# A change to a kernel

A Trainium2 kernel in raw Bass. Each change is traced through the code before it is run; then its result is given, and at the end why.

## The kernel

This version passes the check below. Parts that the changes do not touch are left out, as marked.

~~~python
from contextlib import ExitStack
import concourse.bass as bass
from concourse import mybir
ALU = mybir.AluOpType
ACT = mybir.ActivationFunctionType
AX_X = mybir.AxisListType.X
F32 = mybir.dt.float32
BF16 = mybir.dt.bfloat16
I32 = mybir.dt.int32
I16 = mybir.dt.int16
P = 128
W_K = 12.0
EPS = 1e-12
LAYERS = 2
def ge(eng, sem, value):
    if isinstance(value, int) and value <= 0:
        return
    eng.wait_ge(sem, value)
def recommender_program(nc, items, inputs, alias, features, adj_row, adj_col, adj_val, emb,
                        w_1, w_2, glu1_w, glu1_b, glu2_w, out):
    B, L = items.shape
    N, D = emb.shape
    E = adj_row.shape[0]
    BT = B // P
    BUCKET = 256
    NB = -(-N // BUCKET)
    ROWS = NB * BUCKET
    COLS = E // P
    TAIL = E - COLS * P
    C = 8
    CA = 6
    SG = 8
    GR = -(-(COLS + 1) // (C * SG))
    R = 4
    NK = -(-(SG * C * P + NB * (R - 1)) // (R * P))
    LC = NK * R
    GC = SG * C
    H = GC // 2
    SKIP = NK // 2 + 1
    RANK = 19
    BIG = float(2 ** 23)
    KEPT = 7
    LAST = -(-(COLS + 1 - (GR - 1) * GC) // C)
    NKL = -(-(LAST * C * P + NB * (R - 1)) // (R * P)) // 2 * 2 + 1
    LCL = NKL * R
    SKIPL = NKL // 2 + 1
    FIRST = (LC - LCL) // (2 * R)
    Q = 4
    ECOLS = (GR * SG + Q) * C
    assert GR % 2 == 1 and C == 8 and NB == 49 and 1 < LAST < SG and SG % Q == 0
    assert SG * C * P + NB * (R - 1) + SKIP * R <= (P - 1) * LC and LC == 2 * (SKIP * R - 2)
    assert LAST * C * P + NB * (R - 1) + SKIPL * R <= (P - 1) * LCL and LCL == 2 * (SKIPL * R - 2)
    assert (LC - LCL) % (2 * R) == 0 and NKL < NK
    T = 24
    NT = -(-((E + GR * NB * (R - 1) + NB * (P - 1)) // P) // T) * T
    NST = NT // T
    FAR = float(2 ** 20)
    SR, PR, LEAD = 8, 4, 4
    PACE, AHEAD = 8, 12
    M = 6
    NU = -(-((E + GR * NB * (R - 1) + NB * (P - 1)) // P) // M) * M
    PER = NU // M
    assert T % M == 0 and NT - T < NU <= NT
    def tiles_of(c):
        return min(T, NU - T * c) if isinstance(c, int) else T
    FED = [len(range(u, NU, 2 * T)) for u in range(2 * T)]
    OPEN, NORMS = 5, 8
    assert NT <= N and NST % 2 == 0 and SG % Q == 0 and D == P and 0 < TAIL < P and T % SR == 0 and SR % PR == 0 and LEAD <= PR
    LOOP = 2 * min(NST // 2 - 1, L // 2, NB // 2)
    LG = 4
    NG = -(-L // LG)
    NR = 4
    NS = -(-N // 512)
    REM = N - (NS - 1) * 512
    assert 2 * NG >= NS
    TC = [T * (NST * n // 3) for n in range(4)]
    FITS = "a tile's offset is 256 times the buckets that begin at or before it, less one: 0 to ROWS - 256"
    assert T % 4 == 0 and max(TC[n + 1] - TC[n] for n in range(3)) <= 512
    with ExitStack() as ctx:
        def sb(name, shape, dt=F32):
            return ctx.enter_context(nc.sbuf_tensor(name, shape, dt))
        def sem(name):
            return ctx.enter_context(nc.semaphore(name))
        slots = nc.dram_tensor("sorted_edges", [NT * P // R, 2 * R], F32).ap()
        table1 = nc.dram_tensor("table1", [ROWS, D], F32).ap()
        combined = nc.dram_tensor("combined", [ROWS, D], F32).ap()
        acc = sb("acc", [P, ROWS])
        big = sb("big", [P, ROWS])
        ring = sb("ring", [P, 2 * L * D])
        at = [0]
        def carve(base, words, dt=F32):
            v = base[:, at[0]:at[0] + words]
            at[0] += words
            return v if dt == F32 else v.bitcast(dt)
        e_row = carve(big, ECOLS, I32)
        e_col = carve(big, ECOLS, I32)
        bkt_i = carve(big, ECOLS, I32)
        col_f = carve(big, ECOLS)
        pay = at[0]
        code = carve(big, ECOLS)
        e_val = carve(big, ECOLS)
        bkt = carve(big, ECOLS // 2, BF16)
        at_c = big[:, 0:Q * C * 2 * LC].rearrange("p (h t w n) -> p h t w n", h=Q, t=C, w=2)
        assert Q * C * 2 * LC <= 4 * ECOLS
        pays = big[:, pay:pay + 2 * ECOLS].rearrange("p (w e) -> p e w", w=2)
        block_at = carve(big, NK * P)
        iota_c = carve(big, LC * C // 2, BF16).rearrange("p (c t) -> p c t", t=C)
        hot_c = carve(big, Q * LC * C // 2, BF16).rearrange("p (h c t) -> p h c t", h=Q, t=C)
        pairs = carve(big, NB * (GC // 2 + 2) // 2, BF16).rearrange("p (b t) -> p b t", t=GC // 2 + 2)
        assert at[0] <= ROWS
        at[0] = 0
        tile_iota = carve(ring, NT)
        tile_ge = carve(ring, NT // 2, BF16)
        tally = ring[:, at[0]:at[0] + NB * GC].bitcast(BF16).rearrange("p (h b t) -> p h b t", h=2, t=GC)
        assert NB * GC <= Q * C * P
        at_p = carve(ring, Q * C * P).rearrange("p (h t n) -> p h t n", h=Q, t=C)
        begun = carve(ring, NK * P)
        blank = ring[:, at[0] - NK * P:at[0] - NK * P + 2 * NT].rearrange("p (x w) -> p x w", w=2)
        assert 2 * NT <= NK * P + GR * NB
        gofs = carve(ring, GR * NB).rearrange("p (g b) -> p g b", g=GR)
        delta = carve(ring, GR * (NB + 1)).rearrange("p (g b) -> p g b", g=GR)
        dstep = carve(ring, GR * (NB + 1)).rearrange("p (g b) -> p g b", g=GR)
        hot_b = carve(ring, NB * GC // 2, BF16).rearrange("p (b t) -> p b t", t=GC)
        assert at[0] <= 2 * L * D
        sorted_rows = big[:, 0:-(-NT // P) * 2 * P].rearrange("p (m s w) -> p m s w", w=2, s=P)
        at[0] = 0
        m_lo = carve(ring, NT)
        m_val = carve(ring, NT)
        m_col = carve(ring, NT, I32)
        m_code = ring[:, at[0] + 2 * T * D - NT:at[0] + 2 * T * D].bitcast(I32)
        assert 2 * T * D - NT >= T * D
        msg = carve(ring, 2 * T * D).rearrange("p (s d) -> p s d", d=D)
        onehot = carve(ring, SR * BUCKET).rearrange("p (s r) -> p s r", r=BUCKET)
        assert at[0] <= 2 * L * D
        at[0] = 0
        nh1 = carve(big, L * P)
        xT = carve(big, 2 * LG * P).rearrange("p (s n) -> p s n", s=2)
        ysum = carve(big, 2 * LG * P).rearrange("p (s n) -> p s n", s=2)
        nh2 = carve(big, 2 * LG * P).rearrange("p (s n) -> p s n", s=2)
        hsum = carve(big, 4 * D).rearrange("p (s d) -> p s d", s=4)
        hrow = carve(big, D)
        hsT = carve(big, P)
        bias2 = carve(big, P)
# ... lines 144 to 146 left out
        junk = carve(big, D)
        rown = carve(big, 8)
        normed = carve(big, NR * 2 * D).rearrange("p (s q d) -> p s q d", s=NR, q=2)
        assert at[0] <= ROWS
        seq = ring[:, :].rearrange("p (h l d) -> p h l d", h=2, l=L)
        stage = sb("stage", [P, 4 * 512 * 2])
        ostage = stage[:, :].rearrange("p (s n) -> p s n", s=4)
        gnr = stage[:, 0:4 * D].rearrange("p (s q d) -> p s q d", s=2, q=2)
        sqj = stage[:, 4 * D:6 * D].rearrange("p (q d) -> p q d", q=2)
        ident = sb("ident", [P, P])
        ones = sb("ones", [P, P])
        onesb = sb("onesb", [P, P], BF16)
        lower = sb("lower", [P, P], BF16)
        iota_r = sb("iota_r", [P, BUCKET])
        iota_bc = sb("iota_bc", [P, NB, GC], BF16)
        carry = sb("carry", [P, NB, GC // 2 + 2], BF16)
        iota_l = sb("iota_l", [P, L])
        gate = sb("gate", [P, 3])
        toti = sb("toti", [P, NB], I32)
        toti2 = sb("toti2", [P, NB], I32)
        tot = sb("tot", [P, NB])
        ginv2 = sb("ginv2", [P, 2 * NB])
        ntile = sb("ntile", [P, NB])
        cum = sb("cum", [P, NB])
        start = sb("start", [P, NB])
        picked = sb("picked", [P, NB])
        at[0] = 0
        counts = [carve(stage, GR * NB, dt).rearrange("p (g b) -> p g b", b=NB) for dt in (F32, I32, F32, F32)]
        gcnt, gpad_i, gpad, gcum = counts
        at[0] = 0
        lane = carve(stage, NB * GC // 2, I16).rearrange("p (b t) -> p b t", t=GC)
        summed = carve(stage, NB * (GC // 2 + 2) // 2, I16).rearrange("p (b t) -> p b t", t=GC // 2 + 2)
        block_at_l = carve(stage, NKL * P)
        assert at[0] <= 4 * 512 * 2
        block_id_l = sb("block_id_l", [P, NKL])
        lstart = sb("lstart", [P, GR, NB + 1])
        lscol = sb("lscol", [NB + 1, GR])
        dscol = sb("dscol", [NB + 1, GR])
        dsnow = sb("dsnow", [NB + 1, 1])
        block_id = sb("block_id", [P, NK])
        block_to = sb("block_to", [P, 2, NK], I32)
        iota_p = sb("iota_p", [P, P])
        moved = sb("moved", [P, 2, LC, 2])
        mlo = sb("mlo", [P, 2 * T])
        mval = sb("mval", [P, 2 * T])
        cring = sb("cring", [P, 2 * T], I32)
        startc = sb("startc", [P, 1])
        tile_off = sb("tile_off", [1, NT], I32)
        ahead = sb("ahead", [P, NB])
        first = sb("first", [P, NB])
        round_1 = sb("round_1", [P, NB])
        posf = sb("posf", [P, GC])
        round_2 = sb("round_2", [P, GC])
        place_p = sb("place_p", [P, 2, GC])
        place_c = sb("place_c", [P, 2, GC], BF16)
        idle = sb("idle", [P, Q])
        it_i = sb("it_i", [P, BT, L], I32)
        al_i = sb("al_i", [P, BT, L], I32)
        in_i = sb("in_i", [P, BT, L], I32)
        it_f = sb("it_f", [P, BT, L])
        it_n = sb("it_n", [P, BT, L])
        al_f = sb("al_f", [P, BT, L])
        mask = sb("mask", [P, BT, L])
        maskn = sb("maskn", [P, BT, L])
        mcnt = sb("mcnt", [P, BT])
        mrec = sb("mrec", [P, BT])
        sidf = sb("sidf", [P, L, BT])
        sidi = sb("sidi", [P, L, BT], I32)
        junkl = sb("junkl", [P, BT, L])
        ssq = sb("ssq", [P, 2 * NB])
        ginv = sb("ginv", [P, 2 * NB])
        w1a = sb("w1a", [D, D])
        w1b = sb("w1b", [D, D])
        w2c = sb("w2c", [D, 1])
        g1 = sb("g1", [D, D])
        g2 = sb("g2", [D, D])
        g1T = sb("g1T", [D, D])
        g2T = sb("g2T", [D, D])
        b1c = sb("b1c", [D, 1])
        erow = sb("erow", [L, D])
        eT = sb("eT", [D, L])
        posb = sb("posb", [D, L])
        bank = [ctx.enter_context(nc.psum_tensor(f"bank{i}", [P, 512], F32)) for i in range(8)]
        row_p = bank[0][:, 0:P]
        row_c = bank[1][:, 0:LC]
        def in_bank(bt, k, q):
            return bank[q + (2 * (k % 2) if bt == 0 else 0)]
        def octv(b):
            return bank[b][:, 0:NB * C].rearrange("p (b t) -> p b t", t=C)
        def group_bank(g):
            return bank[4 + 2 * (g % 2)]
        s_edge = sem("s_edge")
        s_sess = sem("s_sess")
        s_wts = sem("s_wts")
        s_cst = sem("s_cst")
        s_az = sem("s_az")
        s_blank = sem("s_blank")
        s_row = sem("s_row")
        s_lat = sem("s_lat")
        s_gate = sem("s_gate")
        s_init = sem("s_init")
        s_zero = sem("s_zero")
        s_v = sem("s_v")
        s_oh1 = sem("s_oh1")
        s_h = sem("s_h")
        s_red = sem("s_red")
        s_ls = sem("s_ls")
        s_lc = sem("s_lc")
        s_lcc = sem("s_lcc")
        s_tge = sem("s_tge")
        s_toff = sem("s_toff")
        s_oh = sem("s_oh")
        s_pre = sem("s_pre")
        s_rk = sem("s_rk")
        s_hc = sem("s_hc")
        s_hp = sem("s_hp")
        s_val = sem("s_val")
        s_valv = sem("s_valv")
        s_pm = sem("s_pm")
        s_bg = sem("s_bg")
        s_dst = sem("s_dst")
        s_to = sem("s_to")
        s_gev = sem("s_gev")
        s_sct = sem("s_sct")
        s_free = sem("s_free")
        s_mtr = sem("s_mtr")
        s_mtc = sem("s_mtc")
        s_mta = sem("s_mta")
        s_meta = sem("s_meta")
        s_meta0 = sem("s_meta0")
        s_mr = sem("s_mr")
        s_mrdy = sem("s_mrdy")
        s_iota = sem("s_iota")
        s_g = [sem(f"s_g{u}") for u in range(2 * T)]
        s_S = sem("s_S")
        s_mm = [sem(f"s_mm{m}") for m in range(M)]
        s_acc = [sem(f"s_acc{m}") for m in range(M)]
        s_t1 = sem("s_t1")
        s_t1a = sem("s_t1a")
        s_t1v = sem("s_t1v")
        s_t1w = sem("s_t1w")
        s_eld = sem("s_eld")
        s_fld = sem("s_fld")
        s_fz = sem("s_fz")
        s_ec = sem("s_ec")
        s_eT = sem("s_eT")
        s_ea = sem("s_ea")
        s_t2 = sem("s_t2")
        s_g2r = sem("s_g2r")
        s_ssq = sem("s_ssq")
        s_cmb = sem("s_cmb")
        s_cw = sem("s_cw")
        s_wT = sem("s_wT")
        s_wTc = sem("s_wTc")
        s_pos = sem("s_pos")
        s_posc = sem("s_posc")
        s_sqv = sem("s_sqv")
        s_nrm = sem("s_nrm")
        s_gi = sem("s_gi")
        s_gn = sem("s_gn")
        s_gnT = sem("s_gnT")
        s_gnc = sem("s_gnc")
        s_sid = sem("s_sid")
        s_sq = s_g[0:2 * NG]
        s_x = sem("s_x")
        s_xc = sem("s_xc")
        s_hs = sem("s_hs")
        s_hT = sem("s_hT")
        s_z = sem("s_z")
        s_th = sem("s_th")
        s_hsc = sem("s_hsc")
# ... lines 318 to 334 left out
        GRP = 7
# ... lines 336 to 391 left out
        def _(pool):
# ... lines 393 to 395 left out
            pool.memset(ones[:, :], 1.0).then_inc(s_cst, 1)
            pool.memset(ident[:, :], 0.0).then_inc(s_cst, 1)
            pool.wait_ge(s_cst, 4)
            pool.affine_select(out=ident[:, :], in_=ident[:, :], compare_op=ALU.not_equal, fill=1.0, base=0,
                               pattern=[[-1, P]], channel_multiplier=1).then_inc(s_cst, 1)
            pool.affine_select(out=lower[:, :], in_=onesb[:, :], compare_op=ALU.is_gt, fill=0.0, base=0,
# ... lines 402 to 411 left out
            pool.iota(block_id[:, :], [[1, NK]], base=-SKIP, channel_multiplier=NK,
                      allow_small_or_imprecise_dtypes=True).then_inc(s_cst, 1)
            pool.iota(iota_r[:, :], [[1, BUCKET]], base=0, channel_multiplier=0,
                      allow_small_or_imprecise_dtypes=True).then_inc(s_cst, 1)
            pool.iota(iota_l[:, :], [[1, L]], base=0, channel_multiplier=0,
                      allow_small_or_imprecise_dtypes=True).then_inc(s_cst, 1)
            pool.wait_ge(s_cst, 11)
            pool.memset(block_id[0:1, 0:SKIP], FAR).then_inc(s_cst, 1)
            pool.iota(blank[:, :, 0:1], [[BUCKET, NT], [0, 1]], base=0, channel_multiplier=0,
                      allow_small_or_imprecise_dtypes=True).then_inc(s_blank, 1)
            pool.memset(blank[:, :, 1:2], 0.0).then_inc(s_blank, 1)
            def opened(n, waits):
                pool.wait_ge(s_gate, n + 1)
                for s, v in waits:
                    ge(pool, s, v)
                pool.tensor_tensor(gate[:, 0:1], gate[:, 1:2], gate[:, 1:2], ALU.add).then_inc(s_gate, 1)
            def scatter(g, h, blocks=NK, skip=0):
                opened(g, [(s_gev, g + 3), (s_to, g + 2)])
                for k in range(blocks):
                    pool.indirect_dma_start(slots, bass.IndirectOffsetOnAxis(block_to[:, h, k:k + 1], 0),
                                            moved[:, h, (skip + k) * R:(skip + k + 1) * R, :].rearrange("p r w -> p (r w)"), None,
                                            bounds_check=NT * P // R - 1, oob_is_err=False).then_inc(s_sct, 16)
                pool.wait_ge(s_free, g + 3)
                pool.wait_ge(s_sct, 16 * (NK * g + blocks))
                pool.tensor_tensor(gate[:, 2:3], gate[:, 1:2], gate[:, 1:2], ALU.add).then_inc(s_free, 1)
# ... lines 437 to 449 left out
            def gather_step(layer, source, c, h):
                pool.wait_ge(s_mr, NST * layer + c + 1)
                for u in range(tiles_of(c)):
                    s = h * T + u
                    if u % PACE == 0:
                        done = NU * layer + T * c + u - AHEAD
                        if done > 0:
                            pool.wait_ge(s_mm[(done - 1) % M], (done - 1) // M + 1)
                    pool.indirect_dma_start(msg[:, s, :], None, source,
                                            bass.IndirectOffsetOnAxis(cring[:, s:s + 1], 0)).then_inc(s_g[s], 16)
            for layer, source in enumerate((emb, table1)):
# ... lines 461 to 481 left out
        def _(act):
# ... lines 483 to 502 left out
            def evacuate(g, h):
                act.wait_ge(s_free, g + 2)
                act.copy(moved[:, h, :, :].rearrange("p c w -> p w c"),
                         group_bank(h)[:, 0:2 * LC].rearrange("p (w c) -> p w c", w=2)).then_inc(s_gev, 1)
# ... lines 507 to 527 left out
            def fetch(layer, c, h):
                ge(act, s_mm[M - 1], PER * layer + T // M * (c - 1))
                act.copy(mlo[:, h * T:(h + 1) * T], m_lo[:, bass.ds(c * T, T)])
                act.copy(mval[:, h * T:(h + 1) * T], m_val[:, bass.ds(c * T, T)])
                act.copy(cring[:, h * T:(h + 1) * T], m_col[:, bass.ds(c * T, T)]).then_inc(s_mr, 1)
            act.wait_ge(s_to, GR + 1)
            act.activation(acc[:, :], ones[:, 0:1].broadcast_to([P, ROWS]), ACT.Copy, scale=0.0).then_inc(s_az, 1)
            act.copy(bank[7][:, 0:BUCKET], iota_r[:, :]).then_inc(s_iota, 1)
            for m in range(-(-NT // P)):
                w = min(P, NT - P * m)
# ... lines 538 to 555 left out
            def emb_rows(c, h):
                act.wait_ge(s_eT, c + 1)
                act.copy(idle[:, h:h + 1], ones[:, 0:1])
                act.copy(gnr[:, h, :, :], big_rows[:, bass.ds(2 * c, 2), :]).then_inc(s_ec, 1)
            with act.Fori(0, LOOP // 2) as i:
                for h in range(2):
# ... lines 562 to 588 left out
            def tanh_step(bt, k):
                m, w = NG * bt + k, min(LG, L - LG * k)
                act.wait_ge(s_z, m + 1)
                ge(act, s_y, NG * (bt - 1) + k + 1)
                for j in range(w):
                    l = LG * k + j
                    last = act.activation(nh1[:, l * P:(l + 1) * P], in_bank(bt, k, 1)[:, j * P:(j + 1) * P],
                                          ACT.Tanh, bias=posb[:, L - 1 - l:L - l])
                last.then_inc(s_th, 1)
            def read_in(bt, k):
                if bt >= BT:
                    return
                m, w = NG * bt + k, min(LG, L - LG * k)
                if k < NG:
                    act.wait_ge(s_x, m + 1)
                    ge(act, s_z, m - 1)
                    act.copy(xT[:, m % 2, 0:w * P], in_bank(bt, k, 0)[:, 0:w * P]).then_inc(s_xc, 1)
                if k:
                    tanh_step(bt, k - 1)
# ... lines 608 to 628 left out
        def _(dve):
# ... lines 630 to 636 left out
            def link(ins):
                chain[0] += 1
                ins.then_inc(s_v, 1)
                dve.wait_ge(s_v, chain[0])
            dve.wait_ge(s_edge, 96)
            dve.wait_ge(s_init, 4)
            link(dve.tensor_single_scalar(bkt_i, e_row, BUCKET.bit_length() - 1, ALU.arith_shift_right))
            link(dve.tensor_copy(bkt, bkt_i))
            dve.wait_ge(s_cst, 2)
            def hot_buckets(g):
                dve.tensor_tensor(hot_b[:, :, :], iota_bc[:, :, :],
                                  bkt[:, bass.ds(g * GC, GC)].unsqueeze(1).broadcast_to([P, NB, GC]),
                                  ALU.is_equal).then_inc(s_oh, 1)
            def count_group(g):
                dve.tensor_tensor(kept[:, g, :, :] if g < KEPT else tally[:, g % 2, :, :], iota_bc[:, :, :],
                                  bkt[:, g * GC:(g + 1) * GC].unsqueeze(1).broadcast_to([P, NB, GC]),
                                  ALU.is_equal).then_inc(s_oh1, 1)
# ... lines 654 to 685 left out
            dve.tensor_tensor(dstep[:, :, 1:NB + 1], delta[:, :, 1:NB + 1], delta[:, :, 0:NB], ALU.subtract).then_inc(s_ls, 1)
            link(dve.tensor_tensor_reduce(picked[0:NB, :], start[0:NB, :], ident[0:NB, 0:NB], 1.0, 0.0,
                                          ALU.mult, ALU.add, startc[0:NB, :]))
            dve.tensor_scalar(tile_ge[0:NB, :], tile_iota[0:NB, :], startc[0:NB, 0:1], None, ALU.is_ge).then_inc(s_tge, 1)
            link(dve.tensor_single_scalar(bkt_i, e_row, BUCKET - 1, ALU.bitwise_and))
            link(dve.tensor_scalar(col_f, e_col, 0.0, float(N - 1), ALU.max, ALU.min))
            link(dve.scalar_tensor_tensor(code, col_f, float(BUCKET), bkt_i, ALU.mult, ALU.add))
            link(dve.scalar_tensor_tensor(code, bkt, 0.0, code, ALU.is_ge, ALU.mult))
            dve.wait_ge(s_lc, 1)
# ... lines 695 to 697 left out
            for n in range(3):
                a, b = TC[n], TC[n + 1]
                dve.tensor_scalar(tile_off[0:1, a:b], bank[5 + n][0:1, 0:b - a], -1.0, float(BUCKET),
                                  ALU.add, ALU.mult).then_inc(s_toff, 1)
            def hot_columns(g, s, h):
                n, r = SG * g + s, s % Q
                dve.wait_ge(s_val, CA * n + CA)
                dve.tensor_tensor(hot_c[:, r, :, :], row_c.unsqueeze(2).broadcast_to([P, LC, C]),
                                  place_c[:, h, s * C:(s + 1) * C].unsqueeze(1).broadcast_to([P, LC, C]),
                                  ALU.is_equal).then_inc(s_hc, 1)
            def hot_partitions(g, s, h):
                n, r = SG * g + s, s % Q
                dve.wait_ge(s_pm, n + 1)
                dve.tensor_tensor(at_p[:, r, :, :], row_p.unsqueeze(1).broadcast_to([P, C, P]),
                                  place_p[:, h, s * C:(s + 1) * C].unsqueeze(2).broadcast_to([P, C, P]),
                                  ALU.is_equal).then_inc(s_hp, 1)
            def last_columns(g, s):
                n, r = SG * g + s, s % Q
                dve.wait_ge(s_hc, n + 1)
                dve.tensor_tensor(at_c[:, r, CA:C, :, :],
                                  hot_c[:, r, :, CA:C].rearrange("p n t -> p t n").unsqueeze(2).broadcast_to([P, C - CA, 2, LC]),
                                  pays[:, bass.ds(n * C + CA, C - CA), :].unsqueeze(3).broadcast_to([P, C - CA, 2, LC]),
                                  ALU.mult).then_inc(s_valv, 1)
            def edges_before(g):
                dve.wait_ge(s_pre, g + 1)
                dve.tensor_reduce(ahead[:, :], octv(5), AX_X, ALU.add).then_inc(s_rk, 1)
            def first_places(g):
                dve.wait_ge(s_rk, RANK * g + 1)
                dve.scalar_tensor_tensor(first[:, :], ahead[:, :], 1.0,
                                         lstart[:, bass.ds(g, 1), 0:NB].rearrange("p o b -> p (o b)"),
                                         ALU.add, ALU.add).then_inc(s_rk, 1)
            def first_rounded(g):
                dve.wait_ge(s_rk, RANK * g + 2)
                dve.tensor_scalar(round_1[:, :], first[:, :], 1.0 / P, BIG, ALU.mult, ALU.add).then_inc(s_rk, 1)
            def first_high(g):
                dve.wait_ge(s_rk, RANK * g + 3)
                dve.tensor_scalar(pairs[:, :, 0:1], round_1[:, :].unsqueeze(2), BIG, None, ALU.subtract).then_inc(s_rk, 1)
            def first_low(g):
                dve.wait_ge(s_rk, RANK * g + 4)
                dve.scalar_tensor_tensor(pairs[:, :, 1:2], pairs[:, :, 0:1], -float(P), first[:, :].unsqueeze(2),
                                         ALU.mult, ALU.add).then_inc(s_rk, 1)
            def pair_counts(g, hot):
                dve.tensor_tensor(pairs[:, :, 2:H + 2], hot[:, :, 0:H], hot[:, :, H:GC], ALU.add).then_inc(s_rk, 1)
            def lane_scan(g):
                dve.wait_ge(s_rk, RANK * g + 6)
                dve.tensor_tensor_scan(summed[:, :, :].rearrange("p b t -> p (b t)"),
                                       carry[:, :, :].rearrange("p b t -> p (b t)"),
                                       pairs[:, :, :].rearrange("p b t -> p (b t)"), 0.0, ALU.mult, ALU.add
                                       ).then_inc(s_rk, 1)
            def second_of_pair(g, hot):
                dve.wait_ge(s_rk, RANK * g + 7)
                dve.tensor_tensor(lane[:, :, H:GC], summed[:, :, 2:H + 2], hot[:, :, H:GC], ALU.mult).then_inc(s_rk, 1)
            def first_of_pair(g, hot):
                dve.tensor_tensor(lane[:, :, 0:H], summed[:, :, 2:H + 2], hot[:, :, H:GC], ALU.subtract).then_inc(s_rk, 1)
            def own_bucket(g, hot):
                dve.wait_ge(s_rk, RANK * g + 9)
                dve.tensor_tensor(lane[:, :, 0:H], lane[:, :, 0:H], hot[:, :, 0:H], ALU.mult).then_inc(s_rk, 1)
            def fold(g, step):
                rows = (49, 25, 13, 7, 4, 2, 1)
                half, skip = rows[step] // 2, rows[step + 1]
                dve.wait_ge(s_rk, RANK * g + 10 + step)
                if skip > 1:
                    last = dve.tensor_tensor(lane[:, 0:half, :], lane[:, 0:half, :],
                                             lane[:, skip:skip + half, :], ALU.add)
                else:
                    last = dve.tensor_tensor(posf[:, :], lane[:, 0, :], lane[:, 1, :], ALU.add)
                last.then_inc(s_rk, 1)
            def place_rounded(g, width):
                dve.wait_ge(s_rk, RANK * g + 16)
                dve.tensor_scalar(round_2[:, :], posf[:, :], (1.0 / width) * (1.0 + 2.0 ** -16), BIG, ALU.mult, ALU.add
                                  ).then_inc(s_rk, 1)
            def place_partition(g, h):
                dve.wait_ge(s_rk, RANK * g + 17)
                dve.tensor_scalar(place_p[:, h, :], round_2[:, :], BIG, None, ALU.subtract).then_inc(s_rk, 1)
            def place_column(g, h, width):
                dve.wait_ge(s_rk, RANK * g + 18)
                dve.scalar_tensor_tensor(place_c[:, h, :], place_p[:, h, :], -float(width), posf[:, :],
                                         ALU.mult, ALU.add).then_inc(s_rk, 1)
            def begun_buckets(g, grid, blocks):
                dve.tensor_copy(dsnow[:, :], dscol[:, bass.ds(g, 1)])
                dve.tensor_scalar(begun[0:NB + 1, 0:blocks * P], grid[0:NB + 1, :], lscol[:, bass.ds(g, 1)], None,
                                  ALU.is_ge).then_inc(s_bg, 1)
            def targets(g, h, number, blocks):
                dve.wait_ge(s_dst, g + 2)
                dve.wait_ge(s_free, g + 2)
                dve.tensor_tensor(block_to[:, h, 0:blocks], bank[7][:, 0:blocks], number[:, :], ALU.add).then_inc(s_to, 1)
# ... lines 784 to 820 left out
                    elif s == 4:
                        pair_counts(g + 1, hot)
                        lane_scan(g + 1)
                    elif s == 5:
                        fold(g + 1, 1)
                    elif s == 6:
                        fold(g + 1, 4)
                    elif s == 7:
                        place_partition(g + 1, 1 - h)
                        place_column(g + 1, 1 - h, width)
            dve.wait_ge(s_lcc, 1)
            dve.tensor_copy(row_c, iota_c[:, :, 0]).then_inc(s_row, 1)
            dve.wait_ge(s_row, 2)
            dve.sem_inc(s_val, Q * CA)
            edges_before(0)
            first_places(0)
            first_rounded(0)
            first_high(0)
            first_low(0)
            pair_counts(0, kept[:, 0])
            lane_scan(0)
            second_of_pair(0, kept[:, 0])
            first_of_pair(0, kept[:, 0])
            own_bucket(0, kept[:, 0])
            for step in range(6):
                fold(0, step)
            place_rounded(0, LC)
            place_partition(0, 0)
            place_column(0, 0, LC)
            for g in range(KEPT - 1):
                sort_group(g, g % 2, LC, kept[:, g + 1])
            with dve.Fori(KEPT // 2, GR // 2 - 1) as i:
                for h in range(2):
                    sort_group(2 * i + h, h)
            sort_group(GR - 3, 0)
            sort_group(GR - 2, 1, LCL)
            dve.wait_ge(s_lat, 3)
            dve.wait_ge(s_rk, RANK * GR)
            for s in range(LAST):
                hot_columns(GR - 1, s, 0)
                hot_partitions(GR - 1, s, 0)
                last_columns(GR - 1, s)
                if s == 0:
                    targets(GR - 2, 1, block_id, NK)
                    begun_buckets(GR - 1, block_at_l, NKL)
            targets(GR - 1, 0, block_id_l, NKL)
            def decode(a, b, n):
                dve.wait_ge(s_mtc, n)
                dve.tensor_single_scalar(m_col[:, a:b], m_code[:, a:b], BUCKET.bit_length() - 1, ALU.arith_shift_right)
                link(dve.tensor_single_scalar(m_code[:, a:b], m_code[:, a:b], BUCKET - 1, ALU.bitwise_and))
                dve.tensor_copy(m_lo[:, a:b], m_code[:, a:b]).then_inc(s_mrdy, 1)
            for m in range(-(-NT // P)):
                w = min(P, NT - P * m)
                dve.wait_ge(s_mtr, m + 1)
                dve.tensor_copy(m_code[:, m * P:m * P + w], bank[m % 2][:, 0:w]).then_inc(s_mtc, 1)
                if m == 0:
                    decode(0, T, 1)
            decode(T, NT, -(-NT // P))
            def one_hot(layer, it, u):
                dve.wait_ge(s_g[u], 16 * (FED[u] * layer + it + 1))
                dve.tensor_scalar(onehot[:, u % SR, :], bank[7][:, 0:BUCKET], mlo[:, u:u + 1], mval[:, u:u + 1],
                                  ALU.is_equal, ALU.mult).then_inc(s_S, 1)
            def session_inputs():
                dve.wait_ge(s_sess, 48)
                dve.tensor_copy(al_f[:, :, :], al_i[:, :, :])
                link(dve.tensor_copy(it_f[:, :, :], it_i[:, :, :]))
                link(dve.tensor_scalar(it_n[:, :, :], it_f[:, :, :], 0.0, float(N), ALU.is_lt, ALU.mult))
                link(dve.tensor_tensor(it_f[:, :, :], it_f[:, :, :], it_n[:, :, :], ALU.add))
                link(dve.tensor_scalar(it_n[:, :, :], it_f[:, :, :], 0.0, float(N - 1), ALU.max, ALU.min))
                link(dve.tensor_scalar(mask[:, :, :], in_i[:, :, :], 0.0, None, ALU.not_equal))
                link(dve.tensor_reduce(mcnt[:, :], mask[:, :, :], AX_X, ALU.add))
                link(dve.reciprocal(mrec[:, :], mcnt[:, :]))
                for bt in range(BT):
                    link(dve.tensor_scalar(maskn[:, bt, :], mask[:, bt, :], mrec[:, bt:bt + 1], None, ALU.mult))
            def session_rows(l, v):
                dve.wait_ge(s_v, v + l)
                for bt in range(BT):
                    last = dve.scalar_tensor_tensor(junkl[:, bt, :], iota_l[:, :], al_f[:, bt, bass.ds(l, 1)],
                                                    it_n[:, bt, :], ALU.is_equal, ALU.mult,
                                                    accum_out=sidf[:, bass.ds(l, 1), bt])
                last.then_inc(s_v, 1)
            def add_embeddings(c, h):
                dve.wait_ge(s_eT, c + 3)
                dve.wait_ge(s_acc[M - 1], PER + T // M * (c + 1) + 1)
                dve.tensor_tensor(acc[:, bass.ds(2 * D * c, 2 * D)], acc[:, bass.ds(2 * D * c, 2 * D)],
                                  bank[5 + h][:, 0:2 * D], ALU.add).then_inc(s_ea, 1)
            def turns(layer, it, n):
                return it * (2 * T // M) + (PER * layer + n)
            def round_step(layer, c, it, h, last=False):
                _, offs = nc.values_load_multi_w_load_instructions(
                    tile_off[:, bass.ds(c * T, T)], engines=[mybir.EngineType.DVE],
                    min_val=0, max_val=ROWS - BUCKET, skip_runtime_bounds_check_because=FITS)
                for u in range(tiles_of(c)):
                    s = h * T + u
                    before = (s - 1) % M
                    off = offs[u]
                    if layer and u == 0:
                        dve.wait_ge(s_ea, c + 2 if not isinstance(c, int) else min(c, NB) + 2)
                    dve.wait_ge(s_acc[before], turns(layer, it, (s - 1) // M + 1 + (before == M - 1)))
                    add = dve.tensor_tensor(acc[:, bass.ds(off, BUCKET)], acc[:, bass.ds(off, BUCKET)],
                                            bank[u % PR][:, 0:BUCKET], ALU.add)
                    add._wait_ge(s_mm[s % M], dve.lower_val(turns(layer, it, s // M + 1)))
                    add.then_inc(s_acc[s % M], 1)
                    if not last or u + LEAD < tiles_of(c):
                        one_hot(layer, it + (1 if h == 1 and u + LEAD >= T else 0), (h * T + u + LEAD) % (2 * T))
                if layer == 0 and not (isinstance(c, int) and c >= L):
                    session_rows(c, v1)
                if layer == 1 and not (isinstance(c, int) and c >= NB):
                    add_embeddings(c, h)
            dve.sem_inc(s_acc[M - 1], 1)
            dve.wait_ge(s_az, 3)
            dve.wait_ge(s_iota, 1)
            for layer in range(LAYERS):
                for u in range(LEAD):
                    one_hot(layer, 0, u)
                if layer == 0:
                    session_inputs()
                    v1 = chain[0]
                else:
                    dve.sem_inc(s_ea, 2)
                with dve.Fori(0, LOOP // 2) as i:
                    for h in range(2):
                        round_step(layer, 2 * i + h, i, h)
                for c in range(LOOP, NST):
                    round_step(layer, c, c // 2, c % 2, last=(c == NST - 1))
                if layer == 0:
                    chain[0] += L
                    dve.wait_ge(s_v, chain[0])
                    dve.tensor_copy(sidi[:, :, :], sidf[:, :, :]).then_inc(s_sid, 1)
                    for g in range(1, NB, 2):
                        dve.wait_ge(s_t1, g + 1)
                        dve.tensor_copy(big[:, 2 * D * g:2 * D * (g + 1)], bank[g % 4][:, 0:2 * D]).then_inc(s_t1v, 1)
                    dve.wait_ge(s_t1w, 16 * (NB // GRP))
                    dve.memset(big_rows[:, emb_full, :], 0.0).then_inc(s_fz, 1)
            dve.wait_ge(s_fld, 32)
            dve.wait_ge(s_mm[M - 1], LAYERS * PER)
            for g in range(NB):
                cols = slice(2 * D * g, 2 * D * (g + 1))
                dve.wait_ge(s_g2r, g + 1)
                dve.scalar_tensor_tensor(ring[:, cols], acc[:, cols], 1.0 / (LAYERS + 1), big[:, cols],
                                         ALU.mult, ALU.add).then_inc(s_cmb, 1)
            v2 = chain[0]
            dve.wait_ge(s_cmb, NB)
            for n in range(2 * (NB // 2)):
                g = 2 * (n // 2) + 1
                cols = slice((2 * g + n % 2) * D, (2 * g + n % 2 + 1) * D)
                ge(dve, s_v, v2 + n - 3)
                last = dve.tensor_tensor_reduce(hsum[:, n % 4, :], acc[:, cols], acc[:, cols],
                                                1.0 / (LAYERS + 1) ** 2, 0.0, ALU.mult, ALU.add,
                                                ssq[:, 2 * g + n % 2:2 * g + n % 2 + 1]).then_inc(s_v, 1)
                chain[0] += 1
            dve.wait_ge(s_v, chain[0])
            dve.sem_inc(s_sqv, 1)
            dve.wait_ge(s_nrm, 1)
            dve.tensor_scalar(ginv[:, :], ginv[:, :], EPS, None, ALU.max).then_inc(s_gi, 1)
            dve.wait_ge(s_gi, 1)
            dve.reciprocal(ginv[:, :], ginv[:, :]).then_inc(s_gi, 1)
            dve.wait_ge(s_gi, 2)
            dve.tensor_scalar(ginv2[:, :], ginv[:, :], 1.0 / (LAYERS + 1), None, ALU.mult).then_inc(s_gi, 1)
            for g in range(NB):
                dve.wait_ge(s_gnT, g + 1)
                dve.tensor_copy(acc[:, 2 * D * g:2 * D * (g + 1)], bank[5 + g % 2][:, 0:2 * D]).then_inc(s_gnc, 1)
            dve.wait_ge(s_cw, 16 * (NB // GRP))
            def read_in(bt, k):
                if bt >= BT or k == NG:
                    return
                dve.wait_ge(s_sq[bt % 2 * NG + k], 16 * (LAYERS * FED[bt % 2 * NG + k] + min(LG, L - LG * k) * (bt // 2 + 1)))
                dve.wait_ge(s_v, chain[0])
                for l in range(LG * k, min(L, LG * k + LG)):
                    if l >= 2:
                        dve.wait_ge(s_v, h_at[l - 2])
                        last = dve.scalar_tensor_tensor(hsum[:, l % 4, :], seq[:, bt % 2, l, :],
                                                        maskn[:, bt, l:l + 1], hsum[:, (l - 2) % 4, :],
                                                        ALU.mult, ALU.add)
                    else:
                        last = dve.tensor_scalar(hsum[:, l, :], seq[:, bt % 2, l, :], maskn[:, bt, l:l + 1],
                                                 None, ALU.mult)
                    last.then_inc(s_v, 1)
                    chain[0] += 1
                    h_at[l] = chain[0]
                if k == NG - 1:
                    dve.wait_ge(s_v, chain[0])
                    if bt:
                        dve.wait_ge(s_hT, bt)
                    dve.tensor_tensor(hrow[:, :], hsum[:, (L - 1) % 4, :], hsum[:, (L - 2) % 4, :],
                                      ALU.add).then_inc(s_hs, 1)
# ... lines 1007 to 1063 left out
        def _(pe):
            pe.wait_ge(s_wts, 112)
            pe.wait_ge(s_cst, 6)
            pe.transpose(bank[5][:, 0:D], g1[:, :], ident[:, :]).then_inc(s_wT, 1)
            pe.transpose(bank[5][:, D:2 * D], g2[:, :], ident[:, :]).then_inc(s_wT, 1)
            pe.transpose(bank[5][:, 2 * D:2 * D + L], erow[:, :], ident[0:L, 0:L]).then_inc(s_wT, 1)
            pe.wait_ge(s_wTc, 3)
            pe.matmul(bank[6][:, 0:L], w1a[:, :], eT[:, :], start=True, stop=True).then_inc(s_pos, 1)
            pe.wait_ge(s_posc, 1)
            for g in range(GR):
                pe.wait_ge(s_oh1, g + 1)
                for s in range(SG):
                    last = pe.matmul(group_bank(g)[:, 0:NB * C], onesb[:, :],
                                     (kept[:, g, :, :] if g < KEPT else tally[:, g % 2, :, :])[:, :, s * C:(s + 1) * C],
                                     start=(s == 0), stop=(s == SG - 1))
                last.then_inc(s_h, 1)
            pe.wait_ge(s_ls, 1)
            for g in range(GR):
                pe.matmul(bank[5][0:NB + 1, g:g + 1], lstart[0:1, g, :], ones[0:1, 0:1], start=True, stop=True)
                last = pe.matmul(bank[5][0:NB + 1, GR + g:GR + g + 1], dstep[0:1, g, :], ones[0:1, 0:1],
                                 start=True, stop=True)
            last.then_inc(s_lc, 1)
            pe.wait_ge(s_lcc, 1)
            pe.wait_ge(s_tge, 1)
            for n in range(3):
                a, b = TC[n], TC[n + 1]
                last = pe.matmul(bank[5 + n][0:1, 0:b - a], onesb[0:NB, 0:1], tile_ge[0:NB, a:b], start=True, stop=True)
            last.then_inc(s_tge, 1)
            pe.wait_ge(s_toff, 3)
            def edges_before(g, hot):
                if hot is hot_b:
                    pe.wait_ge(s_oh, g - KEPT + 1)
                for s in range(SG):
                    last = pe.matmul(octv(5), lower[:, :], hot[:, :, s * C:(s + 1) * C],
                                     start=(s == 0), stop=(s == SG - 1))
                last.then_inc(s_pre, 1)
            def permute(g, s, h, steps):
                n, r = SG * g + s, s % Q
                if s == 0:
                    pe.wait_ge(s_gev, g + 1)
                pe.wait_ge(s_hp, n + 1)
                for t in range(C):
                    if t < CA:
                        pe.wait_ge(s_val, Q * CA + CA * n + t + 1)
                    elif t == CA:
                        pe.wait_ge(s_valv, n + 1)
                    last = pe.matmul(group_bank(h)[:, 0:2 * LC], at_p[:, r, t, :],
                                     at_c[:, r, t, :, :].rearrange("p w c -> p (w c)"),
                                     start=(s == 0 and t == 0), stop=(s == steps - 1 and t == C - 1))
                last.then_inc(s_pm, 1)
            def bucket_steps(g, blocks=NK):
                pe.wait_ge(s_bg, g + 1)
                for k in range(blocks):
                    last = pe.matmul(bank[7][:, k:k + 1], begun[0:NB + 1, k * P:(k + 1) * P], dsnow[:, :],
                                     start=True, stop=True)
                last.then_inc(s_dst, 1)
            pe.wait_ge(s_az, 2)
            pe.sem_inc(s_dst, 1)
            pe.sem_inc(s_gev, 1)
            pe.sem_inc(s_pm, Q)
            edges_before(0, kept[:, 0])
            def sort_group(g, h, hot):
                for s in range(SG):
                    permute(g, s, h, SG)
                    if s == 0:
                        edges_before(g + 1, hot)
                    elif s == 4:
                        bucket_steps(g)
            for g in range(KEPT - 1):
                sort_group(g, g % 2, kept[:, g + 1])
            with pe.Fori(KEPT // 2, GR // 2) as i:
                for h in range(2):
                    sort_group(2 * i + h, h, hot_b)
            for s in range(LAST):
                permute(GR - 1, s, 0, LAST)
                if s == 0:
                    bucket_steps(GR - 1, NKL)
            pe.wait_ge(s_meta0, 16)
            for m in range(-(-NT // P)):
                if m == 1:
                    pe.wait_ge(s_meta, 32)
                w = min(P, NT - P * m)
                ge(pe, s_mtc, m - 1)
                ge(pe, s_mta, m - 1)
                for q in range(2):
                    last = pe.transpose(bank[2 * q + m % 2][:, 0:w], sorted_rows[0:w, m, :, q], ident[0:w, 0:w])
                last.then_inc(s_mtr, 1)
            pe.wait_ge(s_mtc, -(-NT // P))
            pe.wait_ge(s_mta, -(-NT // P))
            def transpose_embeddings(c, h):
                pe.wait_ge(s_ec, c + 1)
                pe.wait_ge(s_ea, c + 1)
                for q in range(2):
                    last = pe.transpose(bank[5 + h][:, q * D:(q + 1) * D], gnr[:, h, q, :], ident[:, :])
                last.then_inc(s_eT, 1)
            def products(layer, c, h):
                for u in range(tiles_of(c)):
                    j = NU * layer + T * c + u
                    pe.wait_ge(s_S, j + 1)
                    pe.matmul(bank[u % PR][:, 0:BUCKET], msg[:, h * T + u, :], onehot[:, u % SR, :],
                              start=True, stop=True).then_inc(s_mm[u % M], 1)
            for layer in range(LAYERS):
                if layer == 1:
                    pe.sem_inc(s_eT, 2)
                for c in range(2):
                    products(layer, c, c)
                    if layer == 1:
                        transpose_embeddings(c, c)
                with pe.Fori(1, LOOP // 2) as i:
                    for h in range(2):
                        products(layer, 2 * i + h, h)
                        if layer == 1:
                            transpose_embeddings(2 * i + h, h)
                for c in range(LOOP, NST):
                    products(layer, c, c % 2)
                    if layer == 1 and c < NB:
                        transpose_embeddings(c, c % 2)
                pe.wait_ge(s_acc[M - 1], PER * (layer + 1) + 1)
                if layer == 1:
                    pe.wait_ge(s_ea, NB + 2)
                for g in range(NB):
                    if layer == 0:
                        ge(pe, (s_t1a, s_t1v)[g % 2], g // 2 - 1)
                    else:
                        ge(pe, s_g2r, g - 3)
                    for q in range(2):
                        last = pe.transpose(bank[g % 4][:, q * D:(q + 1) * D],
                                            acc[:, (2 * g + q) * D:(2 * g + q + 1) * D], ident[:, :])
                    last.then_inc((s_t1, s_t2)[layer], 1)
            pe.wait_ge(s_g2r, NB)
            for g in range(NB):
                pe.wait_ge(s_gn, g + 1)
                ge(pe, s_gnc, g - 1)
                for q in range(2):
                    last = pe.transpose(bank[5 + g % 2][:, q * D:(q + 1) * D], normed[:, g % NR, q, :], ident[:, :])
                last.then_inc(s_gnT, 1)
            def first_product(bt, k):
                m, w = NG * bt + k, min(LG, L - LG * k)
                pe.wait_ge(s_xc, m + 1)
                ge(pe, s_th, m if bt else m - 1)
                pe.matmul(in_bank(bt, k, 1)[:, 0:w * P], w1b[:, :], xT[:, m % 2, 0:w * P], start=True, stop=True).then_inc(s_z, 1)
            def rows_in(bt, k):
                if bt >= BT:
                    return
                m, w = NG * bt + k, min(LG, L - LG * k)
                pe.wait_ge(s_sq[bt % 2 * NG + k], 16 * (LAYERS * FED[bt % 2 * NG + k] + w * (bt // 2 + 1)))
                ge(pe, s_xc, m if bt else m - 1)
                for j in range(w):
                    last = pe.transpose(in_bank(bt, k, 0)[:, j * P:(j + 1) * P], seq[:, bt % 2, LG * k + j, :], ident[:, :])
                last.then_inc(s_x, 1)
            def read_out(bt, k):
                m, w = NG * bt + k, min(LG, L - LG * k)
                pe.wait_ge(s_sg, m + 1)
                ge(pe, s_bm, m - 1)
                for j in range(w):
                    last = pe.matmul(bank[(4, 7)[m % 2]][:, j:j + 1], nh2[:, m % 2, j * P:(j + 1) * P], w2c[:, :],
                                     start=True, stop=True)
                last.then_inc(s_bt, 1)
            def scores(bt, n):
                if bt < 0 or n >= NS:
                    return
                w = 512 if n < NS - 1 else REM
                if n % 2:
                    ge(pe, s_scv, (NS // 2) * bt + n // 2)
                else:
                    ge(pe, s_sca, (-(-NS // 2)) * bt + n // 2)
                pe.matmul(bank[5 + n % 2][:, 0:w], selT[:, :], acc[:, 512 * n:512 * n + w],
                          start=True, stop=True).then_inc(s_sc, 1)
            for k in range(NG):
                rows_in(0, k)
                if k:
                    first_product(0, k - 1)
            first_product(0, NG - 1)
            for w in range(BT + 1):
                if w < BT:
                    pe.wait_ge(s_hs, w + 1)
                    ge(pe, s_bm, NG * w)
                    pe.transpose(bank[4][:, P:2 * P], hrow[:, :], ident[:, :]).then_inc(s_hT, 1)
                    pe.wait_ge(s_hsc, w + 1)
                    pe.matmul(bank[7][:, P:2 * P], g2T[:, :], hsT[:, :], start=True, stop=True).then_inc(s_p2, 1)
                for k in range(NG):
                    if w < BT:
                        m, n = NG * w + k, min(LG, L - LG * k) * P
                        if k == 0 and w == 0:
                            pe.wait_ge(s_th, NG)
# ... lines 1249 to 1257 left out
                    if w and k == 0:
                        pe.wait_ge(s_sn, 5 * w)
                        pe.transpose(bank[4][:, 2 * P:3 * P], sess[:, 1, :], ident[:, :]).then_inc(s_sT, 1)
                        pe.wait_ge(s_sTc, w)
                        pe.wait_ge(s_gnc, NB)
# ... lines 1263 to 1270 left out
_INS = ["r_items", "r_inputs", "r_alias_inputs", "L0_rec_item_features", "L0_rec_adj_row", "L0_rec_adj_col",
        "L0_rec_adj_val", "L0_rec_emb", "L0_rec_w_1", "L0_rec_w_2", "L0_rec_glu1_w", "L0_rec_glu1_b", "L0_rec_glu2_w"]
def kernel(**inputs):
# ... lines 1274 to 1279 left out
    for name in _INS:
        a = _np.ascontiguousarray(inputs[name])
        arrays[f"in_{name}"] = a
        args.append(nc.dram_tensor(f"in_{name}", a.shape, _mybir.dt.from_np(a.dtype), kind="ExternalInput").ap())
    shape = (inputs["r_items"].shape[0], inputs["L0_rec_emb"].shape[0])
    args.append(nc.dram_tensor("scores", shape, _mybir.dt.float32, kind="ExternalOutput").ap())
    recommender_program(nc, *args)
    r = _run(nc, [arrays], core_ids=[0])
    return r.results[0]["scores"]
~~~

## The check

Each version is built for the chip and then run in the instruction-level simulator with its race detector on. The run must end, and the outputs must be finite and agree with the reference within bounds. A version can fail by a data race, a semaphore race, a deadlock, NaN or inf, wrong values, a read of memory that it has not written, or a refusal by the build. The simulator fills memory that was never written with NaN and refuses most reads of bytes that still belong to an earlier tile.

## Change 1, to the kernel above

~~~diff
--- before.py
+++ after.py
@@ -55,7 +55,7 @@
     NT = -(-((E + GR * NB * (R - 1) + NB * (P - 1)) // P) // T) * T
     NST = NT // T
     FAR = float(2 ** 20)
-    SR, PR, LEAD = 8, 4, 4
+    SR, PR, LEAD = 8, 8, 8
     PACE, AHEAD = 8, 12
     M = 6
     NU = -(-((E + GR * NB * (R - 1) + NB * (P - 1)) // P) // M) * M
@@ -229,6 +229,8 @@
         bank = [ctx.enter_context(nc.psum_tensor(f"bank{i}", [P, 512], F32)) for i in range(8)]
         row_p = bank[0][:, 0:P]
         row_c = bank[1][:, 0:LC]
+        def sum_of(u):
+            return bank[u % PR // 2][:, u % 2 * BUCKET:u % 2 * BUCKET + BUCKET]
         def in_bank(bt, k, q):
             return bank[q + (2 * (k % 2) if bt == 0 else 0)]
         def octv(b):
@@ -918,7 +920,7 @@
                         dve.wait_ge(s_ea, c + 2 if not isinstance(c, int) else min(c, NB) + 2)
                     dve.wait_ge(s_acc[before], turns(layer, it, (s - 1) // M + 1 + (before == M - 1)))
                     add = dve.tensor_tensor(acc[:, bass.ds(off, BUCKET)], acc[:, bass.ds(off, BUCKET)],
-                                            bank[u % PR][:, 0:BUCKET], ALU.add)
+                                            sum_of(u), ALU.add)
                     add._wait_ge(s_mm[s % M], dve.lower_val(turns(layer, it, s // M + 1)))
                     add.then_inc(s_acc[s % M], 1)
                     if not last or u + LEAD < tiles_of(c):
@@ -1160,7 +1162,7 @@
                 for u in range(tiles_of(c)):
                     j = NU * layer + T * c + u
                     pe.wait_ge(s_S, j + 1)
-                    pe.matmul(bank[u % PR][:, 0:BUCKET], msg[:, h * T + u, :], onehot[:, u % SR, :],
+                    pe.matmul(sum_of(u), msg[:, h * T + u, :], onehot[:, u % SR, :],
                               start=True, stop=True).then_inc(s_mm[u % M], 1)
             for layer in range(LAYERS):
                 if layer == 1:
~~~

### Trace

1. The hunks.
- Constants: `SR, PR, LEAD` go from 8, 4, 4 to 8, 8, 8. They touch the slots of `onehot`, the PSUM sum slots and the distance by which `one_hot` leads.
- New `sum_of(u)`: bank `u % 8 // 2`, columns `u % 2 * 256` onward, so two sums share each of banks 0 to 3.
- DVE `round_step`: the add reads `sum_of(u)`.
- PE `products`: the matmul writes `sum_of(u)`.

2. Shapes and asserts. `PR // 2` is not what Python evaluates: `u % PR // 2` is `(u % 8) // 2`, range 0..3. u=0 gives bank 0 [0:256], u=1 bank 0 [256:512], u=7 bank 3 [256:512], u=8 bank 0 [0:256]. Each output is 256 fp32, 1 KiB inside one 2 KiB bank, legal for PE writes and for a DVE add with a single PSUM input. `T % SR` is 24 % 8 = 0, `SR % PR` is 0, and `LEAD <= PR` is 8 <= 8. `onehot` keeps its size, so no space changes. Both sides use the same function, so names agree.

3. Is `onehot` overwritten early? `one_hot` for 8 writes slot 0 after add 0 on the DVE. That add carries `add._wait_ge(s_mm[s % M], ...)`, so matmul 0 has finished reading slot 0. At u=20, h=0, the target is s=28, slot `28 % 8` = 4, last read by matmul 20, again waited on. Closed by the add's wait.

4. Is a sum slot overwritten before its add? Matmul 8 waits `s_S >= 9`, which comes from the ninth `one_hot`, issued behind add 0. VectorE is strict FIFO, so the ninth one-hot's `s_S` increment comes after add 0 has finished; the slot distance equals the lead, 8 and 8. The same half is therefore protected by that chain. Accumulation flags: every matmul has `start=True, stop=True`. A start clears the bank's written bits, but neither half accumulates, so the other half's data stays.

5. Can PE write one half while DVE reads the other? Before the loop, `for u in range(LEAD)` issues one-hots 0..7, raising `s_S` to 8. PE then has matmul 0 waiting `s_S >= 1` and matmul 1 waiting `s_S >= 2`; both are met. Matmul 0 increments `s_mm[0]`, add 0 comes once the remaining initial one-hots and `session_inputs()` are through, and reads bank 0 [0:256]. Matmul 1 writes bank 0 [256:512]. If gather 1 arrives late, though, one-hots are issued in order, so one-hot 7 precedes add 0; matmul 1 still has no wait tied to add 0, nor has add 0 any wait on `s_mm[1]`.

6. Middle trip: add 8 reads bank 0, left half, needing `s_mm[8 % 6]`. Matmul 9 writes bank 0, right half, needing only `s_S >= 10`, issued after add 1 and before add 2. So one-hot 9 precedes add 8, with seven adds between, and matmul 9 directly follows matmul 8 on PE. Nothing puts matmul 9 before or after add 8. Reverse direction: add 9 in bank 0 against matmul 16 in bank 0; matmul 16 needs one-hot 16, issued after add 8 but before add 9. Again unordered.

7. Does the old form have this? u=8 and u=9 sat in banks 0 and 1. The next matmul in bank 0 was 12, whose one-hot followed add 8. Every pair in one bank was ordered; the change loses this. The Trainium skill's PSUM page says a TensorE write and a VectorE access in one bank and quadrant collide even at disjoint columns, with guarding by bank. Both span all 128 partitions, so all quadrants coincide. The finding stands.

8. Gathers: tile index 16 needs 4 matmuls finished (16 - 12); one-hot 16 is issued after add 8, so matmuls 0..8 are done. `fetch` of tile c needs the matmuls up to c-2, far behind one-hot 24c. No cycle here.

9. Tail: at c = NST-2, `not last` holds, so one-hots 0..7 of the last tile are issued. `tiles_of(NST-1)` is a multiple of 6, possibly 6. Would one-hots 6 and 7 then wait on gathers never issued? With 6 yes, a hang; with 12 or more no. E is not printed, so this stays open, and it would be met only at the end of layer 0.

10. Layer ends: PE waits `s_acc[M - 1]` before transposing into banks 0..3, and DVE waits `s_t1w` before layer 1's one-hots. These close.

11. Weighing: the same-bank PE write and DVE read are unordered from the first pair of layer 0, ahead of any tail hang. The forecast is a PSUM bank conflict reported as a race.

Verdict before the run: it fails with a data race (chance of passing: 17 in 100).

### Result

The version failed with a data race.

~~~text
PsumBankConflict: PSUM bank conflict (core 0): DVE READ(bank0) and the earlier PE WRITE(bank0) both use PSUM bank 0, partitions 0-31, and nothing orders them: the earlier instruction is PE instruction #1860 and engine DVE is only synchronized with PE instructions through #1859.
Prior Instruction I-20163 :  PE Matmult wait:S[s_S]>=2 out=[dt.float32@bank0_set+256:[[512, 128], [1, 256]]] in=[dt.float32@ring_set+10144:[[12800, 128], [1, 256]], dt.float32@ring_set+3872:[[12800, 128], [1, 128]]] start_tensor_calc=True stop_tensor_calc=True tile_size=(128, 128) tile_position=(0, 0)  update:S[s_mm1]++1
Current Instruction I-13564 : DVE TensorTensor wait:S[s_mm0]>=R[DVE_tmp_13561] out=[dt.float32@acc_set:R[DVE_tmp_13567][[12544, 128], [1, 256]]] in=[dt.float32@acc_set:R[DVE_tmp_13567][[12544, 128], [1, 256]], dt.float32@bank0_set:[[512, 128], [1, 256]]] op=AluOpType.add  update:S[s_acc0]++1
~~~

## Trying a fix

Step 5 found this fault: I-20163 is matmul 1 (s_S>=2, bank0+256, s_mm1), I-13564 is add 0 on bank0, waiting only on s_mm0. Step 6's reverse case needs LEAD 7: one-hot 8 must follow add 1. Each even add must also await its odd partner's matmul.

~~~diff
--- before.py
+++ after.py
@@ -56,5 +56,5 @@
     NST = NT // T
     FAR = float(2 ** 20)
-    SR, PR, LEAD = 8, 8, 8
+    SR, PR, LEAD = 8, 8, 7
     PACE, AHEAD = 8, 12
     M = 6
@@ -922,5 +922,5 @@
                     add = dve.tensor_tensor(acc[:, bass.ds(off, BUCKET)], acc[:, bass.ds(off, BUCKET)],
                                             sum_of(u), ALU.add)
-                    add._wait_ge(s_mm[s % M], dve.lower_val(turns(layer, it, s // M + 1)))
+                    add._wait_ge(s_mm[(s | 1) % M], dve.lower_val(turns(layer, it, s // M + 1)))
                     add.then_inc(s_acc[s % M], 1)
                     if not last or u + LEAD < tiles_of(c):
~~~

Both matmuls of a bank now precede its adds, and one-hot 2k+8 follows add 2k+1, so matmul 2k+8 follows both adds. M and every tile count are even, so the odd partner exists and its count is unchanged. Message offset 3872 gives NT 1248; LAST > 1 then puts NU at 1230 or more, leaving at least 6 sums in the last tile, likely more than LEAD. The left-out waits carry the remaining risk, a small one. Chance of passing: 88 in 100.

The patched version passed the check.

The run confirms that ordering each bank's pair both ways clears the conflict; the patched version was not run on a chip. The patch cures the fault and keeps eight sum slots in four banks. It gives up one step of lead, 8 to 7, and each even add's overlap with its odd partner's matmul. Neither hunk was tested alone. The forecast's 1230 and 6 recount correctly, and no other printed place needs the mend.

## Why change 1 failed

The Trainium skill's PSUM page decides this. TensorE writing and VectorE reading one bank and quadrant at the same time collide, even at disjoint columns, so the guard must be per bank. Before the change each sum had its own bank, and a lead equal to the four slots put the next matmul of that bank behind its add.

On a chip the result would be harmed if the two overlap: the skill page reports error 1004 and wrong data for colliding reads.

The trace in hindsight. Step 5 decided it, and step 6's reverse direction showed why the wait on the odd matmul would not be enough alone. Step 7 supplied the rule.

Step 6 is false in "with seven adds between": one-hot 9 follows add 1, so adds 2 to 7 come before add 8, which is six. Its conclusion is unaffected.

Step 9 left the tail open because E is not printed, but the message, the asserts and the patched version's pass settle it. NT is 1248, so NST is 52 and the last tile starts at 1224. That range of NU makes GR 19, and `1 < LAST` then asks for COLS of at least 1160, which puts NU at 1230 or more; with 6 sums in the last tile the patched version's lead of 7 would hang, and it passed, so NU is 1236 or more. The last tile has at least 12 sums, so neither a lead of 8 nor the patched version's 7 waits there for a gather that is never issued.

To carry over. When a change packs two PSUM sums into one bank and the same quadrants, check that every TensorE write to either half is ordered with every VectorE or ScalarE access to the other half, because a slot distance that protects each half does not protect the bank.
